# Double-buffered residual buffer X3, with the last batch's cross projection, residual add and third layer norm rescheduled

A Trainium2 kernel in raw Bass, reviewed for correctness before it was run.

## The reference

~~~python
import numpy as np
import jax
import jax.numpy as jnp
def _softmax(x, axis=-1):
    return jax.nn.softmax(x, axis=axis)
def _gelu(x):
    return jax.nn.gelu(x, approximate=True)
def _silu(x):
    return jax.nn.silu(x)
def _sigmoid(x):
    return jax.nn.sigmoid(x)
def _layernorm(x, axis=-1, eps=1e-05):
    m = jnp.mean(x, axis=axis, keepdims=True)
    v = jnp.var(x, axis=axis, keepdims=True)
    return (x - m) / jnp.sqrt(v + eps)
def _scatter_add(tgt, idx, src, axis=0):
    return tgt.at[idx].add(src)
def _segment_sum(src, seg, n):
    return jax.ops.segment_sum(src, seg, n)
kernel_name = 'mk_pixart_seq_d1_seqx_r4_846424'
def setup_inputs(seed: int=0):
    np.random.seed(seed)
    _w = jnp.asarray
    def _rec_inputs():
        import jax
        import jax.numpy as jnp
        _rk = jax.random.key(seed)
        x = -0.0002928 + 1 * jax.random.normal(jax.random.fold_in(_rk, 1), (32, 256, 256), jnp.float32)
        _lenS = 256 - jax.random.randint(jax.random.fold_in(_rk, 7), (32,), 0, max(1, 256 // 4) + 1, jnp.int32)
        _lenS2 = 256 - jax.random.randint(jax.random.fold_in(_rk, 8), (32,), 0, max(1, 256 // 4) + 1, jnp.int32)
        cond_1024 = 0.0061147 + 1.02565 * jax.random.normal(jax.random.fold_in(_rk, 11), (32, 256), jnp.float32)
        _ctx_1024P = jax.random.normal(jax.random.fold_in(_rk, 12), (32, 16, 256), jnp.float32)
        _ctx_1024c = jax.random.dirichlet(jax.random.fold_in(_rk, 512), 0.3 * jnp.ones((16,), jnp.float32), (32, 256))
        _ctx_1024t = jnp.einsum('bsk,bkd->bsd', _ctx_1024c, _ctx_1024P)
        _ctx_1024t = _ctx_1024t * jax.lax.rsqrt(jnp.mean(jnp.square(_ctx_1024t)) + 1e-12) * 0.953939
        ctx_1024 = -0.00265004 + 0.998804 * (_ctx_1024t + 0.3 * jax.random.normal(jax.random.fold_in(_rk, 612), (32, 256, 256), jnp.float32))
        return (x, cond_1024, ctx_1024)
    x, cond_1024, ctx_1024 = _rec_inputs()
    def _L0_xcond_setup():
        import jax, jax.numpy as jnp
        import numpy as np
        LN_EPS = 1e-06
        def _ln(x):
            mu = jnp.mean(x, axis=-1, keepdims=True)
            var = jnp.var(x, axis=-1, keepdims=True)
            return (x - mu) * jax.lax.rsqrt(var + LN_EPS)
        key = jax.random.key(seed)
        H, NH = (256, 16)
        B, N, S = (4, 256, 77)
        MLP = int(H * 4.0)
        ks = jax.random.split(key, 20)
        s = 1.0 / np.sqrt(H)
        return {'x': jax.random.normal(ks[0], (B, N, H), jnp.float32), 'c': jax.random.normal(ks[1], (B, H), jnp.float32), 'context': jax.random.normal(ks[2], (B, S, H), jnp.float32), 'W_mod': jax.random.normal(ks[3], (H, 6 * H), jnp.float32) * s, 'b_mod': jnp.zeros((6 * H,), jnp.float32), 'W_qkv': jax.random.normal(ks[4], (H, 3 * H), jnp.float32) * s, 'b_qkv': jnp.zeros((3 * H,), jnp.float32), 'W_proj': jax.random.normal(ks[5], (H, H), jnp.float32) * s, 'b_proj': jnp.zeros((H,), jnp.float32), 'W_qc': jax.random.normal(ks[6], (H, H), jnp.float32) * s, 'b_qc': jnp.zeros((H,), jnp.float32), 'W_kvc': jax.random.normal(ks[7], (H, 2 * H), jnp.float32) * s, 'b_kvc': jnp.zeros((2 * H,), jnp.float32), 'W_cproj': jax.random.normal(ks[8], (H, H), jnp.float32) * s, 'b_cproj': jnp.zeros((H,), jnp.float32), 'W_mlp1': jax.random.normal(ks[9], (H, MLP), jnp.float32) * s, 'b_mlp1': jnp.zeros((MLP,), jnp.float32), 'W_mlp2': jax.random.normal(ks[10], (MLP, H), jnp.float32) * (1.0 / np.sqrt(MLP)), 'b_mlp2': jnp.zeros((H,), jnp.float32)}
    _L0_xcond_all = _L0_xcond_setup()
    _L0_xcond_in = {k: v for k, v in _L0_xcond_all.items() if k in ('W_mod', 'b_mod', 'W_qkv', 'b_qkv', 'W_proj', 'b_proj', 'W_qc', 'b_qc', 'W_kvc', 'b_kvc', 'W_cproj', 'b_cproj', 'W_mlp1', 'b_mlp1', 'W_mlp2', 'b_mlp2')}
    del _L0_xcond_all
    return {'x': x, 'cond_1024': cond_1024, 'ctx_1024': ctx_1024, 'L0_xcond_W_mod': _L0_xcond_in['W_mod'], 'L0_xcond_b_mod': _L0_xcond_in['b_mod'], 'L0_xcond_W_qkv': _L0_xcond_in['W_qkv'], 'L0_xcond_b_qkv': _L0_xcond_in['b_qkv'], 'L0_xcond_W_proj': _L0_xcond_in['W_proj'], 'L0_xcond_b_proj': _L0_xcond_in['b_proj'], 'L0_xcond_W_qc': _L0_xcond_in['W_qc'], 'L0_xcond_b_qc': _L0_xcond_in['b_qc'], 'L0_xcond_W_kvc': _L0_xcond_in['W_kvc'], 'L0_xcond_b_kvc': _L0_xcond_in['b_kvc'], 'L0_xcond_W_cproj': _L0_xcond_in['W_cproj'], 'L0_xcond_b_cproj': _L0_xcond_in['b_cproj'], 'L0_xcond_W_mlp1': _L0_xcond_in['W_mlp1'], 'L0_xcond_b_mlp1': _L0_xcond_in['b_mlp1'], 'L0_xcond_W_mlp2': _L0_xcond_in['W_mlp2'], 'L0_xcond_b_mlp2': _L0_xcond_in['b_mlp2']}
def reference(x, cond_1024, ctx_1024, L0_xcond_W_mod, L0_xcond_b_mod, L0_xcond_W_qkv, L0_xcond_b_qkv, L0_xcond_W_proj, L0_xcond_b_proj, L0_xcond_W_qc, L0_xcond_b_qc, L0_xcond_W_kvc, L0_xcond_b_kvc, L0_xcond_W_cproj, L0_xcond_b_cproj, L0_xcond_W_mlp1, L0_xcond_b_mlp1, L0_xcond_W_mlp2, L0_xcond_b_mlp2):
    import jax
    import jax.numpy as jnp
    def _L0_xcond_ref(x, c, context, W_mod, b_mod, W_qkv, b_qkv, W_proj, b_proj, W_qc, b_qc, W_kvc, b_kvc, W_cproj, b_cproj, W_mlp1, b_mlp1, W_mlp2, b_mlp2):
        import jax, jax.numpy as jnp
        import numpy as np
        LN_EPS = 1e-06
        def _ln(x):
            mu = jnp.mean(x, axis=-1, keepdims=True)
            var = jnp.var(x, axis=-1, keepdims=True)
            return (x - mu) * jax.lax.rsqrt(var + LN_EPS)
        B, N, H = x.shape
        NH = 16
        hd = H // NH
        scale = hd ** (-0.5)
        c_proj = jax.nn.silu(c) @ W_mod + b_mod
        shift_a, scale_a, gate_a, shift_m, scale_m, gate_m = jnp.split(c_proj, 6, axis=-1)
        def modulate(t, shift, sc):
            return t * (1 + sc[:, None]) + shift[:, None]
        x_norm = modulate(_ln(x), shift_a, scale_a)
        qkv = x_norm @ W_qkv + b_qkv
        q, k, v = jnp.split(qkv, 3, axis=-1)
        q = q.reshape(B, N, NH, hd).transpose(0, 2, 1, 3)
        k = k.reshape(B, N, NH, hd).transpose(0, 2, 1, 3)
        v = v.reshape(B, N, NH, hd).transpose(0, 2, 1, 3)
        attn_w = jax.nn.softmax(jnp.einsum('bhqd,bhkd->bhqk', q, k) * scale, axis=-1)
        attn_out = jnp.einsum('bhqk,bhkd->bhqd', attn_w, v)
        attn_out = attn_out.transpose(0, 2, 1, 3).reshape(B, N, H)
        attn_out = attn_out @ W_proj + b_proj
        x = x + gate_a[:, None] * attn_out
        S = context.shape[1]
        q_c = _ln(x) @ W_qc + b_qc
        kv_c = _ln(context) @ W_kvc + b_kvc
        k_c, v_c = jnp.split(kv_c, 2, axis=-1)
        q_c = q_c.reshape(B, N, NH, hd).transpose(0, 2, 1, 3)
        k_c = k_c.reshape(B, S, NH, hd).transpose(0, 2, 1, 3)
        v_c = v_c.reshape(B, S, NH, hd).transpose(0, 2, 1, 3)
        c_attn_w = jax.nn.softmax(jnp.einsum('bhqd,bhsd->bhqs', q_c, k_c) * scale, axis=-1)
        c_attn_out = jnp.einsum('bhqs,bhsd->bhqd', c_attn_w, v_c)
        c_attn_out = c_attn_out.transpose(0, 2, 1, 3).reshape(B, N, H)
        c_attn_out = c_attn_out @ W_cproj + b_cproj
        x = x + c_attn_out
        x_norm2 = modulate(_ln(x), shift_m, scale_m)
        h = jax.nn.gelu(x_norm2 @ W_mlp1 + b_mlp1)
        h = h @ W_mlp2 + b_mlp2
        x = x + gate_m[:, None] * h
        return x
    x = _L0_xcond_ref(x, cond_1024, ctx_1024, L0_xcond_W_mod, L0_xcond_b_mod, L0_xcond_W_qkv, L0_xcond_b_qkv, L0_xcond_W_proj, L0_xcond_b_proj, L0_xcond_W_qc, L0_xcond_b_qc, L0_xcond_W_kvc, L0_xcond_b_kvc, L0_xcond_W_cproj, L0_xcond_b_cproj, L0_xcond_W_mlp1, L0_xcond_b_mlp1, L0_xcond_W_mlp2, L0_xcond_b_mlp2)
    return x
_drawn_inputs = setup_inputs
def setup_inputs(seed=0):
    import zlib
    import numpy as np
    out = dict(_drawn_inputs(seed))
    spreads = {'L0_xcond_b_mod': (0.0, 0.1),
     'L0_xcond_b_qkv': (0.0, 0.1),
     'L0_xcond_b_proj': (0.0, 0.1),
     'L0_xcond_b_qc': (0.0, 0.578),
     'L0_xcond_b_kvc': (0.0, 0.1),
     'L0_xcond_b_cproj': (0.0, 0.1),
     'L0_xcond_b_mlp1': (0.0, 0.1),
     'L0_xcond_b_mlp2': (0.0, 0.1)}
    factors = {}
    for name, (base, spread) in spreads.items():
        noise = np.random.default_rng([zlib.crc32(name.encode()), seed]).standard_normal(out[name].shape)
        drawn = base * np.exp(spread * noise) if base else spread * noise
        out[name] = jnp.asarray(drawn.astype(out[name].dtype))
    for name, factor in factors.items():
        out[name] = (out[name] * factor).astype(out[name].dtype)
    return out
~~~

## The kernel before

This version passed the check below.

Parts that the change does not touch are left out, as marked.

~~~python
from contextlib import ExitStack
import concourse.bass as bass
from concourse import mybir
F32 = mybir.dt.float32
F16 = mybir.dt.float16
ALU = mybir.AluOpType
ACT = mybir.ActivationFunctionType
AX_X = mybir.AxisListType.X
P = 128
LN_EPS = 1e-6
TILES = 16
SHIFT_UNIT = 64.0
PLAN = {
    "max_self": (0, 0, 0), "exp_self": (0, 1, 6), "max_cross": (2, 1, 0), "exp_cross": (3, 0, 6),
    "load_x": (-2, 1, 13), "ln1": (-1, 0, 0), "norm1": (-1, 0, 6), "t1": (-1, 0, 8), "t1_hi": (-1, 0, 9),
    "t1_lo": (-1, 0, 10), "q": (-1, 0, 14), "q_hi": (-1, 0, 15), "q_lo": (-1, 0, 15), "stack_q": (-1, 1, 5),
    "k": (-1, 1, 2), "k_hi": (-1, 1, 2), "k_lo": (-1, 1, 6), "stack_k": (-1, 1, 6), "v": (-1, 1, 11),
    "v_hi": (-1, 1, 11), "split_self": (0, 0, 15), "m_self": (0, 1, 1), "m_copy_self": (0, 1, 2),
    "o_gather_self": (1, 0, 11), "o_recip_self": (1, 0, 12), "r_out_self": (1, 0, 15), "r_back_self": (1, 1, 1),
    "o_norm_self": (1, 1, 1), "o_hi_self": (1, 1, 3), "o_lo_self": (1, 1, 4), "rows_a": (0, 1, 1),
    "xr": (0, 1, 13), "proj": (1, 1, 6), "x2": (1, 1, 9), "x2_add": (1, 1, 12), "ln2": (1, 1, 13),
    "norm2": (2, 0, 1), "t2": (2, 0, 2), "t2_hi": (2, 0, 2), "t2_lo": (2, 0, 3), "qc": (2, 0, 5),
# ... lines 23 to 26 left out
    "o_gather_cross": (3, 1, 11), "o_recip_cross": (3, 1, 12), "r_out_cross": (3, 1, 12),
    "r_back_cross": (3, 1, 14), "o_norm_cross": (4, 0, 3), "o_hi_cross": (4, 0, 3), "o_lo_cross": (4, 0, 4),
    "cproj": (4, 0, 7), "x3": (4, 0, 7), "ln3": (4, 0, 8), "norm3": (4, 0, 12), "rows_b": (4, 0, 1),
    "t3": (4, 0, 12), "t3_hi": (4, 0, 13), "t3_lo": (4, 0, 14), "xm": (4, 1, 3), "mlp1_0": (4, 1, 0),
    "mlp1_1": (4, 1, 0), "mlp1_2": (4, 1, 0), "mlp1_3": (4, 1, 0), "gelu": (4, 1, 0), "g_hi_0": (4, 1, 4),
    "g_hi_1": (4, 1, 4), "g_hi_2": (4, 1, 6), "g_hi_3": (4, 1, 8), "g_lo_0": (4, 1, 10), "g_lo_1": (4, 1, 10),
# ... lines 33 to 35 left out
BANK = {
    "m_self": 0, "m_cross": 2, "qc": 0, "cproj": 2, "tc": 1, "kc": 0, "t3": 0, "mlp1_0": 0, "mlp1_1": 2,
    "mlp1_2": 1, "mlp1_3": 2, "vc": 0, "t1": 2, "proj": 2, "mlp2": 1, "q": 2, "k": 1, "v": 1, "t2": 2,
}
AHEAD = {
    0: {"exp_self": -1, "load_x": 9, "ln1": 12, "norm1": 18, "t1": 8, "t1_hi": 8, "t1_lo": 8, "q": 8, "q_hi": 7,
        "q_lo": 7, "o_gather_self": 1, "o_recip_self": -1, "t2_hi": -1, "xc": 1, "normc": -2, "kc_hi": -1,
        "vc_hi": -5, "mlp2_0": 1, "store": -5},
    1: {"load_x": 8, "ln1": 8, "norm1": 8, "t1": 8, "t1_hi": 7, "t1_lo": 7, "q": 9, "q_hi": 10, "q_lo": 8,
        "k": 10, "r_out_self": 1, "r_back_self": 3, "o_norm_self": 3, "load_c": 3, "tc_hi": 2, "tc_lo": 1,
        "o_gather_cross": 1, "g_hi_1": -2, "g_lo_3": 1, "y": 1, "y_add": 1},
    2: {"m_self": 1, "tc": -3, "stack_kc": 5, "g_hi_3": 1, "g_lo_2": -5, "g_lo_3": -4, "mlp2_0": -2},
    28: {"mlp2_3": 2},
    29: {"t1": -1, "v": 1, "o_gather_cross": 1, "o_recip_cross": 2, "r_out_cross": -3, "r_back_cross": -1,
        "mlp1_0": -3, "mlp1_1": -3, "mlp1_2": -3, "mlp1_3": -3, "gelu": -3, "g_hi_0": 1, "g_hi_2": 1, "g_hi_3": 2,
        "g_lo_0": 5, "g_lo_1": 5, "g_lo_2": 5, "g_lo_3": 5, "y": 2, "y_add": 2, "store": 6},
    30: {"r_out_cross": -1, "xm": -6, "g_hi_0": -6, "g_hi_1": -6, "g_hi_2": -6, "g_hi_3": -6, "g_lo_0": -6,
        "g_lo_1": -6, "g_lo_2": -6, "g_lo_3": -5, "mlp2_0": -3, "mlp2_1": -1, "mlp2_2": -3, "mlp2_3": -3, "y": -1,
        "y_add": -1},
    31: {"max_cross": 2, "exp_cross": 8, "k": -1, "k_hi": -1, "r_back_self": 1, "qc_lo": 1, "normc": 4,
        "split_cross": 2, "m_cross": 3, "m_copy_cross": 4, "o_gather_cross": 7, "o_recip_cross": 8,
        "o_norm_cross": 2, "o_hi_cross": 2, "cproj": -4, "x3": -10, "ln3": -9, "norm3": -8, "t3": -8, "t3_hi": -8,
        "t3_lo": -8, "xm": -8, "mlp1_0": -8, "mlp1_1": -8, "mlp1_2": -8, "mlp1_3": -8, "gelu": -8, "g_hi_0": -4,
        "g_hi_1": -4, "g_hi_2": -2, "g_hi_3": -2, "g_lo_0": 2, "g_lo_1": 2, "g_lo_2": 2, "g_lo_3": 1, "mlp2_1": 1,
        "mlp2_2": 3, "mlp2_3": -4, "y": -2, "y_add": -2, "store": -1},
}
PE_ORDER = ("m_self", "m_cross", "qc", "cproj", "tc", "kc", "t3", "mlp1_0", "mlp1_1", "mlp1_2", "mlp1_3", "vc", "t1",
            "proj", "mlp2", "q", "k", "v", "t2")
AV_AFTER = 6
class Batch:
    def __init__(self, n):
        self.n, self.pair, self.u = n, n // 2, n % 2
def moment(step, n):
    lag, half, slot = PLAN[step]
    return ((n + lag) * 2 + half) * TILES + slot - AHEAD.get(n, {}).get(step, 0)
class Timeline:
    def __init__(self, batches, kinds):
        self.steps, self.max, self.exp, self.av = {}, {}, {}, {}
        for n in range(batches):
            b = Batch(n)
            for kind in kinds:
                for t in range(0, TILES, 2):
                    self.max[moment(f"max_{kind}", n) + t] = (kind, b, t)
# ... lines 79 to 92 left out
        self.tenant_before = {}
        for bank in set(BANK.values()):
            self.tenant_before.update({unit[1:]: before[1:] for unit, before in predecessors(
                (moment("mlp2_0" if u == "mlp2" else u, n), i, u, n)
                for i, u in enumerate(PE_ORDER) if BANK[u] == bank for n in range(batches)).items()})
        self.first = min(at for _, at in self.steps)
        self.last = max(max(at for _, at in self.steps), max(self.av))
def block_kernel(nc, x, cond, ctx_in, W_mod, b_mod, W_qkv, b_qkv, W_proj, b_proj, W_qc, b_qc, W_kvc, b_kvc,
                 W_cproj, b_cproj, W_mlp1, b_mlp1, W_mlp2, b_mlp2, out):
    NB, T, D = x.shape
    F = W_mlp1.shape[1]
    C, FC = D // P, F // P
    NH = 16
    HD = D // NH
    assert (NB, T, D, HD, C, FC) == (32, 256, 256, 16, 2, 8)
    PAIRS = NH // 2
    KINDS = ("self", "cross")
# ... lines 110 to 117 left out
    with ExitStack() as stack:
        def sb(name, shape, dt=F32):
            return stack.enter_context(nc.sbuf_tensor(name, shape, dt))
        def psum(name, banks):
            return stack.enter_context(nc.psum_tensor(name, [P, banks, 512], F32))
        def sem(name):
            return stack.enter_context(nc.semaphore(name))
        def sems(name):
            return [sem(f"{name}_{u}") for u in range(2)]
        max_ps, exp_ps, o_ps, dense_ps = psum("max_ps", 2), psum("exp_ps", 2), psum("o_ps", 1), psum("dense_ps", 3)
        w_shapes = {"qkv": (C, 3 * D), "proj": (C, D), "qc": (C, D), "kvc": (C, 2 * D), "cproj": (C, D),
                    "mlp1": (C, F), "mlp2": (FC, D)}
        w_dram = {"qkv": W_qkv, "proj": W_proj, "qc": W_qc, "kvc": W_kvc, "cproj": W_cproj,
                  "mlp1": W_mlp1, "mlp2": W_mlp2}
        w_hi = {n: sb(f"{n}_hi", [P, *s], F16) for n, s in w_shapes.items()}
        w_lo = {n: sb(f"{n}_lo", [P, *s], F16) for n, s in w_shapes.items()}
        ident = sb("ident", [P, P])
        ident16 = sb("ident16", [P, P], F16)
        neg_half = sb("neg_half", [P, 2])
        gelu_primer = sb("gelu_primer", [P, 1])
        bc_rows = sb("bc_rows", [P, D])
        cols_a_all = sb("cols_a_all", [P, NB, 6])
        cols_b_all = sb("cols_b_all", [P, NB, C + FC])
        cols_c = sb("cols_c", [P, 2 * C])
        X = sb("X", [P, 2, 2, D])
        Ctx = sb("Ctx", [P, 2, D])
        XR = sb("XR", [P, 2, D])
        X2 = sb("X2", [P, 2, 2, D])
        XC = sb("XC", [P, 2, 2, D])
        X3 = sb("X3", [P, 2, D])
        Y = sb("Y", [P, 2, D])
        LN = ("1", "2", "c", "3")
        xn = {k: sb(f"xn{k}", [P, 2, D]) for k in LN}
        stats = {k: sb(f"stats{k}", [P, 2, 6]) for k in LN}
        mv = {k: sb(f"mv{k}", [P, 2, 2]) for k in LN}
        ve = {k: sb(f"ve{k}", [P, 2]) for k in LN}
        nm = {k: sb(f"nm{k}", [P, 2]) for k in LN}
        rs = {k: sb(f"rs{k}", [P, 2]) for k in LN}
        xt = {k: sb(f"xt{k}", [P, 2, C, T], F16) for k in LN}
        rows_a = sb("rows_a", [P, 2, 2, D])
        rows_b = sb("rows_b", [P, 2, 2, D])
        split = {n: sb(f"split_{n}", [P, 2, C, T], F16) for n in ("q", "k", "qc", "kc")}
        q_stack = {k: sb(f"q_stack_{k}", [P, 2, PAIRS, T], F16) for k in KINDS}
        k_stack = {k: sb(f"k_stack_{k}", [P, 2, PAIRS, T], F16) for k in KINDS}
        V = {k: sb(f"V_{k}", [P, 2, 2, NH, 2 * HD]) for k in KINDS}
        mx = {k: sb(f"mx_{k}", [P, 2, 2, PAIRS]) for k in KINDS}
        mh_wide = {k: sb(f"mh_{k}", [P, P + 32], F16) for k in KINDS}
        mh = {k: mh_wide[k][:, 0:64].rearrange("p (q a s r) -> p q a s r", q=2, a=2, s=2) for k in KINDS}
        mt = {k: sb(f"mt_{k}", [32, T], F16) for k in KINDS}
        probs = sb("probs", [P, 8, 2 * T])
        o_sb = {k: sb(f"o_sb_{k}", [P, 2, C * T]) for k in KINDS}
# ... lines 169 to 173 left out
        G = sb("G", [P, FC, T])
        g_split = sb("g_split", [P, 2, FC, T], F16)
        def dram(name, shape, dt=F32):
            return nc.dram_tensor(name, shape, dt, kind="Internal").ap()
# ... lines 178 to 193 left out
        norm_step = {k: sem(f"norm_step_{k}") for k in LN}
        hi_done = {n: sem(f"hi_{n}") for n in ("t1", "t2", "tc", "t3", "q", "k", "qc", "kc")}
        g_hi, g_lo = sem("g_hi"), sem("g_lo")
        xr_done, xc_done, xm_done = sem("xr_done"), sem("xc_done"), sem("xm_done")
        x2_done, y_done, half_ready = sem("x2_done"), sem("y_done"), sem("half_ready")
        x_in, c_in, stored = sems("x_in"), sems("c_in"), sems("stored")
        rows_a_in, rows_b_in = sems("rows_a_in"), sems("rows_b_in")
# ... lines 201 to 209 left out
        LAST = NB - 1
        QKV_OF = {"q": "self", "k": "self", "qc": "cross", "kc": "cross"}
        STACK_DMAS = {"q": 6, "k": 6, "qc": 6, "kc": 6}
        PART = 3 * HD
# ... lines 214 to 224 left out
        stage = {"qkv": flat(probs)[:, 0:C * 3 * D], "proj": flat(probs)[:, C * 3 * D:C * 4 * D], "mlp1": flat(G),
                 "kvc": flat(o_sb["self"]), "qc": flat(o_n["self"]), "cproj": flat(o_n["cross"]),
                 "mlp2": g_split[:].rearrange("p s f t -> p (s f t)").bitcast(F32)}
        staged = {n: t.rearrange("p (k n) -> p k n", k=w_shapes[n][0]) for n, t in stage.items()}
        W_ORDER = ("qkv", "mlp1", "kvc", "proj", "qc", "cproj", "mlp2")
        EARLY_W = W_ORDER[:-1]
        w_wait = {"qkv": (0, 16), "mlp1": (1, 16), "kvc": (2, 64), "proj": (2, 64), "qc": (2, 64), "cproj": (2, 64),
                  "mlp2": (3, 16)}
        STACKED_COLS = {"qkv": [(0, HD ** -0.5), (D, 1.0)], "qc": [(0, HD ** -0.5)], "kvc": [(0, 1.0)]}
        PLAIN_COLS = {"qkv": slice(2 * D, 3 * D), "qc": None, "kvc": slice(D, 2 * D)}
# ... lines 235 to 247 left out
        MOD = room[0:NB, 0:6 * D]
# ... lines 249 to 254 left out
        room3, room4 = (t[:].rearrange("p u a b -> p (u a b)") for t in (X2, XC))
        b_rows = {n: room3[0:NB, i * D:(i + 1) * D] for i, n in enumerate(("v", "proj", "cproj", "mlp2"))}
        gb_a, gb_m, bc_row = (room4[0:NB, i * D:(i + 1) * D] for i in range(3))
        cT = sb("cT", [P, C, NB])
# ... lines 259 to 272 left out
        def _(sp):
# ... lines 274 to 289 left out
            for name in W_ORDER[4:]:
                load_weight(name)
            for name, src, start in (("v", b_qkv, 2 * D), ("proj", b_proj, 0), ("cproj", b_cproj, 0), ("mlp2", b_mlp2, 0)):
                nc.sync.dma_start(b_rows[name], bass.AP(tensor=src.tensor, offset=start, ap=[[0, NB], [1, D]])
                                  ).then_inc(late_in, 16)
# ... lines 295 to 322 left out
            def load_rows(b, dst, src, s):
                row = src[b.n:b.n + 1].rearrange("a r d -> a (r d)")
                nc.sync.dma_start(dst[:, b.u].rearrange("p r d -> p (r d)"), row.to_broadcast([P, 2 * D])
                                  ).then_inc(s[b.u], 16)
            def do_stack(b, n):
# ... lines 328 to 376 left out
            def store(b):
                if b.n == LAST:
                    for t in range(2):
                        sp_wait(y_done, b.n + 1 + t)
                        nc.sync.dma_start(out[b.n:b.n + 1, t * P:(t + 1) * P].rearrange("a p d -> p (a d)"), Y[:, t]
                                          ).then_inc(stored[b.u], 16)
                    return
                sp_wait(y_done, b.n + 1)
                nc.sync.dma_start(out[b.n:b.n + 1].rearrange("a (t p) d -> p (a t) d", p=P), Y[:]
                                  ).then_inc(stored[b.u], 16)
            def at(slot, due):
                if (b := due("load_x")):
                    load_x(b)
                if (b := due("rows_a")):
                    sp_wait(taken["proj"], b.n - 1)
                    load_rows(b, rows_a, rows_a_dram, rows_a_in)
                if (b := due("rows_b")):
                    sp_wait(taken["mlp2"], b.n - 1)
                    load_rows(b, rows_b, rows_b_dram, rows_b_in)
                if (b := due("load_c")):
                    load_c(b)
# ... lines 398 to 416 left out
        def _(pe):
# ... lines 418 to 572 left out
            def at(slot, due):
# ... lines 574 to 585 left out
                if (b := due("cproj")):
                    pe.wait_ge(ot_lo["cross"], b.n + 1)
                    tokens_out(b, "cproj", ot["cross"], "cproj", 0)
                if (b := due("tc")):
                    turn(b, "tc", "c")
                if (b := due("kc")):
                    pe.wait_ge(taken["tc"], b.n + 1)
                    features_out(b, "kc", xt["c"], "kvc", 0)
                if (b := due("t3")):
                    turn(b, "t3", "3")
                for i in range(4):
                    if (b := due(f"mlp1_{i}")):
                        pe.wait_ge(taken["t3"], b.n + 1)
                        features_out(b, f"mlp1_{i}", xt["3"], "mlp1", 2 * i * P)
                if (b := due("vc")):
# ... lines 601 to 620 left out
        def _(act):
# ... lines 622 to 633 left out
            def turn_hi(b, unit, k, scales):
# ... lines 635 to 637 left out
                if scales is None:
                    last = nc.scalar.activation(xt[k][:, 0].rearrange("p c t -> p (c t)"), bank(unit), ACT.Copy)
                else:
                    for c in range(C):
                        last = nc.scalar.activation(xt[k][:, 0, c], bank(unit)[:, c * T:(c + 1) * T], ACT.Copy,
                                                    scale=scales[c])
                last.then_inc(hi_done[unit], 1)
            def bank(unit):
                return dense_ps[:, BANK[unit]]
            def project_hi(b, n, biases):
                act.wait_ge(ready[n], b.n + 1)
                wait_dmas_before(act, stacked[n], b, STACK_DMAS[n])
                for c in range(C):
                    last = nc.scalar.activation(split[n][:, 1, c], bank(n)[:, c * T:(c + 1) * T], ACT.Identity,
                                                bias=biases[c])
                last.then_inc(hi_done[n], 1)
            def keep_values(b, unit, kind):
                act.wait_ge(ready[unit], b.n + 1)
                wait_count(act, av_done[kind], (b.n - 1) * 4)
                nc.scalar.activation(V[kind][:, b.u].rearrange("p t h (e n) -> p (t h) e n", n=2)[:, :, :, 0],
                                     bank(unit).rearrange("p (h e) -> p h e", e=HD), ACT.Copy).then_inc(taken[unit], 1)
            act.wait_ge(consts, 1)
            def gelu_hi(b, i):
# ... lines 661 to 664 left out
            def at(slot, due):
# ... lines 666 to 682 left out
                for kind in KINDS:
                    if (b := due(f"o_hi_{kind}")) and not (kind == "cross" and b.n == LAST):
                        act.wait_ge(o_mult[kind], b.n + 1)
                        wait_count(act, ready["proj" if kind == "self" else "cproj"], b.n)
                        nc.scalar.activation(ot[kind][:, 0], o_n[kind][:], ACT.Copy).then_inc(ot_hi[kind], 1)
                if (b := due("tc_hi")):
# ... lines 689 to 691 left out
                if (b := due("vc_hi")):
                    keep_values(b, "vc", "cross")
                if (b := due("t3_hi")):
                    if b.n == 0:
                        act.wait_ge(dve_set, 12)
                    turn_hi(b, "t3", "3", [cols_b_all[:, b.n, c:c + 1] for c in range(C)])
                if (b := due("gelu")):
                    nc.scalar.activation(gelu_primer[:], neg_half[:, 0:1], ACT.Gelu_apprx_tanh)
                    wait_count(act, g_lo, b.n * 4)
                    for i in range(4):
                        act.wait_ge(ready[f"mlp1_{i}"], b.n + 1)
                        for m in range(2):
                            f = 2 * i + m
                            last = nc.scalar.activation(G[:, f], bank(f"mlp1_{i}")[:, m * T:(m + 1) * T],
                                                        ACT.Gelu_apprx_tanh, bias=cols_b_all[:, b.n, C + f:C + f + 1])
                        last.then_inc(taken[f"mlp1_{i}"], 1)
# ... lines 708 to 726 left out
        def _(dve):
# ... lines 728 to 750 left out
            for i in range(3):
                last = nc.vector.tensor_tensor(MOD[:, i * 512:(i + 1) * 512], (max_ps, max_ps, exp_ps)[i][0:NB, i % 2],
                                               b_mod_rows[:, i * 512:(i + 1) * 512], ALU.add)
            last.then_inc(dve_set, 1)
            dve.wait_ge(pe_set, 3)
# ... lines 756 to 773 left out
            def late_setup():
# ... lines 775 to 785 left out
                dve.wait_ge(pe_set, 5)
                nc.vector.tensor_tensor(v_bias, max_ps[0:NB, 1, 0:D], b_rows["v"], ALU.add).then_inc(dve_set, 1)
                for m in range(FC):
                    nc.vector.tensor_scalar_add(cols_b_all[:, :, C + m], max_ps[:, 0, m * NB:(m + 1) * NB], b_m1_col[:, m:m + 1])
# ... lines 790 to 794 left out
                dve.wait_ge(pe_set, 8)
                nc.vector.tensor_tensor(bc_row, exp_ps[0:NB, 0, 0:D], b_rows["cproj"], ALU.add)
                nc.vector.tensor_tensor(gb_m, MOD[:, 5 * D:6 * D], b_rows["mlp2"], ALU.mult).then_inc(dve_set, 1)
                dve.wait_ge(pe_set, 9)
                then(nc.vector.tensor_tensor(gb_a, exp_ps[0:NB, 1, 0:D], b_rows["proj"], ALU.add))
                nc.vector.tensor_tensor(gb_a, gb_a, MOD[:, 2 * D:3 * D], ALU.mult).then_inc(dve_set, 1)
                dve.wait_ge(dve_set, 12)
            def bank(unit):
                return dense_ps[:, BANK[unit]]
            def statistics(b, k, src):
                for t in range(2):
                    last = nc.vector.bn_stats(stats[k][:, t], src[:, t])
# ... lines 807 to 812 left out
            def turn_lo(b, unit, k, scales):
                dve.wait_ge(hi_done[unit], b.n + 1)
                if scales is None:
                    last = nc.vector.tensor_tensor(xt[k][:, 1].rearrange("p c t -> p (c t)"), bank(unit),
                                                   xt[k][:, 0].rearrange("p c t -> p (c t)"), ALU.subtract)
                else:
                    for c in range(C):
                        last = nc.vector.scalar_tensor_tensor(out=xt[k][:, 1, c], in0=bank(unit)[:, c * T:(c + 1) * T],
                                                              scalar=scales[c], in1=xt[k][:, 0, c],
                                                              op0=ALU.mult, op1=ALU.subtract)
                last.then_inc(taken[unit], 1)
            def project_lo(b, n, biases):
                dve.wait_ge(hi_done[n], b.n + 1)
                for c in range(C):
                    last = nc.vector.scalar_tensor_tensor(out=split[n][:, 0, c], in0=bank(n)[:, c * T:(c + 1) * T],
                                                          scalar=biases[c], in1=split[n][:, 1, c],
                                                          op0=ALU.add, op1=ALU.subtract)
                last.then_inc(taken[n], 1)
            def split_maxima(b, kind):
# ... lines 832 to 839 left out
            def at(slot, due):
                for kind in KINDS:
                    if (b := due(f"split_{kind}")):
                        split_maxima(b, kind)
                    if (b := due(f"m_copy_{kind}")):
                        dve.wait_ge(ready[f"m_{kind}"], b.n + 1)
                        wait_dmas_before(dve, mrow_in[kind], b, 2)
                        nc.vector.tensor_copy(mt[kind][:], bank(f"m_{kind}")[0:32, 0:P].bitcast(F16)
                                              ).then_inc(taken[f"m_{kind}"], 1)
                if (m := line.max.get(slot)):
# ... lines 850 to 854 left out
                if (b := due("ln1")):
                    dve.wait_ge(x_in[b.u], dmas(b, 1))
                    statistics(b, "1", X[:, b.u])
                for kind in KINDS:
                    if (b := due(f"o_recip_{kind}")) and kind == "cross" and b.n == LAST:
                        dve.wait_ge(ready["cproj"], b.n)
                        for c in range(C):
                            dve.wait_ge((o_d_in, o_n_in)[c][kind][b.u], b.pair * 16 * (c + 1) + 16 * 4)
                            then(nc.vector.reciprocal(o_rb[kind][:, c], o_rb[kind][:, c]))
                            then(nc.vector.tensor_tensor(o_n[kind][:, c], o_n[kind][:, c], o_rb[kind][:, c], ALU.mult))
                            then(nc.vector.tensor_copy(ot[kind][:, 0, c], o_n[kind][:, c]))
                            last = nc.vector.tensor_tensor(ot[kind][:, 1, c], o_n[kind][:, c], ot[kind][:, 0, c], ALU.subtract)
                        last.then_inc(ot_lo[kind], 1)
                    elif b:
                        dve.wait_ge(o_d_in[kind][b.u], dmas(b, 1))
                        wait_dmas_before(dve, r_out[kind], b, 1)
                        nc.vector.reciprocal(o_r[kind][:], o_d[kind][:]).then_inc(o_recip[kind], 1)
                    if (b := due(f"o_lo_{kind}")) and not (kind == "cross" and b.n == LAST):
                        dve.wait_ge(ot_hi[kind], b.n + 1)
                        nc.vector.tensor_tensor(ot[kind][:, 1], o_n[kind][:], ot[kind][:, 0], ALU.subtract
                                                ).then_inc(ot_lo[kind], 1)
                if (b := due("x3")):
                    dve.wait_ge(ready["cproj"], b.n + 1)
                    dve.wait_ge(xc_done, b.n + 1)
                    wait_count(dve, y_done, b.n)
                    nc.vector.tensor_tensor(X3[:].rearrange("p t d -> p (t d)"), bank("cproj"),
                                            XC[:, b.u].rearrange("p t d -> p (t d)"), ALU.add).then_inc(taken["cproj"], 1)
                if (b := due("ln3")):
                    dve.wait_ge(taken["cproj"], b.n + 1)
                    statistics(b, "3", X3)
                if (b := due("tc_lo")):
                    turn_lo(b, "tc", "c", None)
                if (b := due("kc_lo")):
                    project_lo(b, "kc", [cols_c[:, C + c:C + c + 1] for c in range(C)])
                if (b := due("t3_lo")):
                    turn_lo(b, "t3", "3", [cols_b_all[:, b.n, c:c + 1] for c in range(C)])
                if (b := due("x2")):
                    dve.wait_ge(ready["proj"], b.n + 1)
                    dve.wait_ge(rows_a_in[b.u], dmas(b, 1))
                    wait_count(dve, xc_done, b.n - 1)
                    nc.vector.tensor_tensor(X2[:, b.u], bank("proj").rearrange("p (t d) -> p t d", t=2),
                                            rows_a[:, b.u, 0:1].to_broadcast([P, 2, D]), ALU.mult).then_inc(taken["proj"], 1)
                if (b := due("ln2")):
                    dve.wait_ge(x2_done, b.n + 1)
                    statistics(b, "2", X2[:, b.u])
                if (b := due("t1_lo")):
                    turn_lo(b, "t1", "1", [cols_a_all[:, b.n, 4 + c:5 + c] for c in range(C)])
                if (b := due("q_lo")):
                    project_lo(b, "q", [cols_a_all[:, b.n, c:c + 1] for c in range(C)])
                if (b := due("k_lo")):
                    project_lo(b, "k", [cols_a_all[:, b.n, C + c:C + c + 1] for c in range(C)])
                if (b := due("y")) and b.n == LAST:
                    dve.wait_ge(rows_b_in[b.u], dmas(b, 1))
                    wait_dmas_before(dve, stored, b, 1)
                    dve.wait_ge(xm_done, b.n + 1)
                    for t in range(2):
                        dve.wait_ge(half_ready if t == 0 else ready["mlp2"], 1 if t == 0 else b.n + 1)
                        then(nc.vector.tensor_tensor(Y[:, t], (bank("mlp2") if t == 0 else max_ps[:, 0])[:, t * D:(t + 1) * D], rows_b[:, b.u, 0], ALU.mult))
                        nc.vector.tensor_tensor(Y[:, t], Y[:, t], X3[:, t], ALU.add).then_inc(y_done, 1)
                elif b:
                    dve.wait_ge(ready["mlp2"], b.n + 1)
                    dve.wait_ge(rows_b_in[b.u], dmas(b, 1))
                    wait_dmas_before(dve, stored, b, 1)
                    nc.vector.tensor_tensor(Y[:], bank("mlp2").rearrange("p (t d) -> p t d", t=2),
                                            rows_b[:, b.u, 0:1].to_broadcast([P, 2, D]), ALU.mult).then_inc(taken["mlp2"], 1)
                for i in range(4):
                    if (b := due(f"g_hi_{i}")) and b.n >= LAST - 1:
                        dve.wait_ge(taken[f"mlp1_{i}"], b.n + 1)
                        if i == 0:
                            dve.wait_ge(ready["mlp2"], b.n)
                            dve.wait_ge(g_hi, b.n * 4)
                            dve.wait_ge(g_lo, b.n * 4)
                        nc.vector.tensor_copy(g_split[:, 0, 2 * i:2 * i + 2], G[:, 2 * i:2 * i + 2]).then_inc(g_hi, 1)
                    if (b := due(f"g_lo_{i}")) and b.n >= LAST - 1:
                        dve.wait_ge(g_hi, b.n * 4 + i + 1)
                        nc.vector.tensor_tensor(g_split[:, 1, 2 * i:2 * i + 2], G[:, 2 * i:2 * i + 2],
                                                g_split[:, 0, 2 * i:2 * i + 2], ALU.subtract).then_inc(g_lo, 1)
                if (b := due("t2_lo")):
                    turn_lo(b, "t2", "2", None)
                if (b := due("qc_lo")):
                    project_lo(b, "qc", [cols_c[:, c:c + 1] for c in range(C)])
                if (b := due("lnc")):
                    dve.wait_ge(c_in[b.u], dmas(b, 1))
                    statistics(b, "c", Ctx)
            slots(at, late_setup)
        @block.gpsimd
        def _(pool):
            nc.gpsimd.memset(ident[:], 0.0).then_inc(ident_zero, 1)
            pool.wait_ge(ident_zero, 1)
            nc.gpsimd.affine_select(out=ident[:], in_=ident[:], compare_op=ALU.not_equal, fill=1.0, base=0,
                                    pattern=[[-1, P]], channel_multiplier=1).then_inc(ident_made, 1)
            pool.wait_ge(ident_made, 1)
            nc.gpsimd.tensor_copy(ident16[:], ident[:])
            nc.gpsimd.memset(neg_half[:], -0.5)
            nc.gpsimd.memset(k_stack["self"][:], SHIFT_UNIT).then_inc(zeroed, 1)
            pool.wait_ge(pe_set, 2)
            for kind in KINDS:
                last = nc.gpsimd.memset(V[kind][:], 1.0)
            last.then_inc(consts, 1)
            def late_setup():
                pool.wait_ge(w_hi_done, len(W_ORDER))
                nc.gpsimd.tensor_tensor(w_lo["mlp2"][:], staged["mlp2"], w_hi["mlp2"][:], ALU.subtract).then_inc(consts, 1)
            def last_setup():
                pool.wait_ge(sp_set, 16 * 6)
                nc.gpsimd.memset(k_stack["cross"][:], SHIFT_UNIT).then_inc(consts, 1)
            def normalise(b, k, src):
                pool.wait_ge(mv_done[k], b.n + 1)
                nc.gpsimd.tensor_scalar(ve[k][:], mv[k][:, :, 1], LN_EPS, 1.0, ALU.add, ALU.mult).then_inc(norm_step[k], 1)
                nc.gpsimd.tensor_scalar(nm[k][:], mv[k][:, :, 0], -1.0, 0.0, ALU.mult, ALU.add)
                pool.wait_ge(norm_step[k], b.n * 3 + 1)
                nc.gpsimd.tensor_tensor(rs[k][:], ve[k][:], neg_half[:], ALU.pow).then_inc(norm_step[k], 1)
                pool.wait_ge(norm_step[k], b.n * 3 + 2)
                unit = {"1": "t1", "2": "t2", "c": "tc", "3": "t3"}[k]
                wait_count(pool, ready[unit], b.n)
                for t in range(2):
                    last = nc.gpsimd.tensor_scalar(xn[k][:, t], src[:, t], nm[k][:, t:t + 1], rs[k][:, t:t + 1],
                                                   ALU.add, ALU.mult)
                last.then_inc(norm_step[k], 1)
            def at(slot, due):
                for kind in KINDS:
                    if (b := due(f"o_norm_{kind}")) and not (kind == "cross" and b.n == LAST):
                        pool.wait_ge(o_n_in[kind][b.u], dmas(b, 2))
                        pool.wait_ge(o_rb_in[kind][b.u], dmas(b, 2))
                        nc.gpsimd.tensor_tensor(o_n[kind][:], o_n[kind][:], o_rb[kind][:], ALU.mult).then_inc(o_mult[kind], 1)
                if (b := due("norm1")):
                    normalise(b, "1", X[:, b.u])
                if (b := due("xr")):
                    pool.wait_ge(rows_a_in[b.u], dmas(b, 1))
                    wait_count(pool, x2_done, b.n)
                    nc.gpsimd.tensor_tensor(XR[:], X[:, b.u], rows_a[:, b.u, 1:2].to_broadcast([P, 2, D]), ALU.add
                                            ).then_inc(xr_done, 1)
                if (b := due("x2_add")):
                    pool.wait_ge(taken["proj"], b.n + 1)
                    pool.wait_ge(xr_done, b.n + 1)
                    nc.gpsimd.tensor_tensor(X2[:, b.u], X2[:, b.u], XR[:], ALU.add).then_inc(x2_done, 1)
                if (b := due("xc")):
                    pool.wait_ge(x2_done, b.n + 1)
                    wait_count(pool, taken["cproj"], b.n - 1)
                    nc.gpsimd.tensor_tensor(XC[:, b.u], X2[:, b.u],
                                            bc_rows[:].rearrange("p (a d) -> p a d", a=1).to_broadcast([P, 2, D]), ALU.add
                                            ).then_inc(xc_done, 1)
                if (b := due("xm")):
                    pool.wait_ge(taken["cproj"], b.n + 1)
                    pool.wait_ge(rows_b_in[b.u], dmas(b, 1))
                    pool.wait_ge(norm_step["3"], b.n * 3 + 3)
                    nc.gpsimd.tensor_tensor(X3[:], X3[:], rows_b[:, b.u, 1:2].to_broadcast([P, 2, D]), ALU.add
                                            ).then_inc(xm_done, 1)
                if (b := due("norm3")):
                    normalise(b, "3", X3)
                if (b := due("y_add")) and b.n < LAST:
                    pool.wait_ge(taken["mlp2"], b.n + 1)
                    pool.wait_ge(xm_done, b.n + 1)
                    nc.gpsimd.tensor_tensor(Y[:], Y[:], X3[:], ALU.add).then_inc(y_done, 1)
                for i in range(4):
                    if (b := due(f"g_lo_{i}")) and b.n < LAST - 1:
                        pool.wait_ge(g_hi, b.n * 4 + i + 1)
                        nc.gpsimd.tensor_tensor(g_split[:, 1, 2 * i:2 * i + 2], G[:, 2 * i:2 * i + 2],
                                                g_split[:, 0, 2 * i:2 * i + 2], ALU.subtract).then_inc(g_lo, 1)
                if (b := due("norm2")):
                    normalise(b, "2", X2[:, b.u])
                if (b := due("normc")):
                    normalise(b, "c", Ctx)
            slots(at, late_setup, last_setup)
_INS = ["x", "cond_1024", "ctx_1024"] + [f"L0_xcond_{n}" for n in (
    "W_mod", "b_mod", "W_qkv", "b_qkv", "W_proj", "b_proj", "W_qc", "b_qc", "W_kvc", "b_kvc",
    "W_cproj", "b_cproj", "W_mlp1", "b_mlp1", "W_mlp2", "b_mlp2")]
def kernel(**inputs):
    import numpy as np
    import concourse.bacc as bacc
    from concourse.bass_utils import run_bass_kernel_spmd
    nc = bacc.Bacc("TRN2", target_bir_lowering=False, num_devices=1)
    arrays, args = {}, []
    for name in _INS:
        a = np.ascontiguousarray(inputs[name])
        arrays[f"in_{name}"] = a
        args.append(nc.dram_tensor(f"in_{name}", a.shape, mybir.dt.from_np(a.dtype), kind="ExternalInput").ap())
    args.append(nc.dram_tensor("out_x", inputs["x"].shape, F32, kind="ExternalOutput").ap())
# ... lines 1032 to 1034 left out
~~~

## The change

The residual after cross attention, `X3`, gets one slot per batch parity, so a batch can write its residual while the previous batch is still finishing its MLP and output add. The wait in `x3` is relaxed by one batch to match, and every reader of `X3` indexes `b.u`. With that freedom the tail is shortened: for batch 31, `cproj`, `x3`, `ln3` and `norm3` move 12 to 18 slots earlier, into the time when batch 30's MLP is running.

~~~diff
--- before.py
+++ after.py
@@ -53,9 +53,9 @@
         "g_lo_1": -6, "g_lo_2": -6, "g_lo_3": -5, "mlp2_0": -3, "mlp2_1": -1, "mlp2_2": -3, "mlp2_3": -3, "y": -1,
         "y_add": -1},
     31: {"max_cross": 2, "exp_cross": 8, "k": -1, "k_hi": -1, "r_back_self": 1, "qc_lo": 1, "normc": 4,
         "split_cross": 2, "m_cross": 3, "m_copy_cross": 4, "o_gather_cross": 7, "o_recip_cross": 8,
-        "o_norm_cross": 2, "o_hi_cross": 2, "cproj": -4, "x3": -10, "ln3": -9, "norm3": -8, "t3": -8, "t3_hi": -8,
+        "o_norm_cross": 2, "o_hi_cross": 2, "cproj": 8, "x3": 6, "ln3": 7, "norm3": 10, "t3": -8, "t3_hi": -8,
         "t3_lo": -8, "xm": -8, "mlp1_0": -8, "mlp1_1": -8, "mlp1_2": -8, "mlp1_3": -8, "gelu": -8, "g_hi_0": -4,
         "g_hi_1": -4, "g_hi_2": -2, "g_hi_3": -2, "g_lo_0": 2, "g_lo_1": 2, "g_lo_2": 2, "g_lo_3": 1, "mlp2_1": 1,
         "mlp2_2": 3, "mlp2_3": -4, "y": -2, "y_add": -2, "store": -1},
 }
@@ -143,9 +143,9 @@
         Ctx = sb("Ctx", [P, 2, D])
         XR = sb("XR", [P, 2, D])
         X2 = sb("X2", [P, 2, 2, D])
         XC = sb("XC", [P, 2, 2, D])
-        X3 = sb("X3", [P, 2, D])
+        X3 = sb("X3", [P, 2, 2, D])
         Y = sb("Y", [P, 2, D])
         LN = ("1", "2", "c", "3")
         xn = {k: sb(f"xn{k}", [P, 2, D]) for k in LN}
         stats = {k: sb(f"stats{k}", [P, 2, 6]) for k in LN}
@@ -875,14 +875,14 @@
                                                 ).then_inc(ot_lo[kind], 1)
                 if (b := due("x3")):
                     dve.wait_ge(ready["cproj"], b.n + 1)
                     dve.wait_ge(xc_done, b.n + 1)
-                    wait_count(dve, y_done, b.n)
-                    nc.vector.tensor_tensor(X3[:].rearrange("p t d -> p (t d)"), bank("cproj"),
+                    wait_count(dve, y_done, b.n - 1)
+                    nc.vector.tensor_tensor(X3[:, b.u].rearrange("p t d -> p (t d)"), bank("cproj"),
                                             XC[:, b.u].rearrange("p t d -> p (t d)"), ALU.add).then_inc(taken["cproj"], 1)
                 if (b := due("ln3")):
                     dve.wait_ge(taken["cproj"], b.n + 1)
-                    statistics(b, "3", X3)
+                    statistics(b, "3", X3[:, b.u])
                 if (b := due("tc_lo")):
                     turn_lo(b, "tc", "c", None)
                 if (b := due("kc_lo")):
                     project_lo(b, "kc", [cols_c[:, C + c:C + c + 1] for c in range(C)])
@@ -909,9 +909,9 @@
                     dve.wait_ge(xm_done, b.n + 1)
                     for t in range(2):
                         dve.wait_ge(half_ready if t == 0 else ready["mlp2"], 1 if t == 0 else b.n + 1)
                         then(nc.vector.tensor_tensor(Y[:, t], (bank("mlp2") if t == 0 else max_ps[:, 0])[:, t * D:(t + 1) * D], rows_b[:, b.u, 0], ALU.mult))
-                        nc.vector.tensor_tensor(Y[:, t], Y[:, t], X3[:, t], ALU.add).then_inc(y_done, 1)
+                        nc.vector.tensor_tensor(Y[:, t], Y[:, t], X3[:, b.u, t], ALU.add).then_inc(y_done, 1)
                 elif b:
                     dve.wait_ge(ready["mlp2"], b.n + 1)
                     dve.wait_ge(rows_b_in[b.u], dmas(b, 1))
                     wait_dmas_before(dve, stored, b, 1)
@@ -996,16 +996,16 @@
                 if (b := due("xm")):
                     pool.wait_ge(taken["cproj"], b.n + 1)
                     pool.wait_ge(rows_b_in[b.u], dmas(b, 1))
                     pool.wait_ge(norm_step["3"], b.n * 3 + 3)
-                    nc.gpsimd.tensor_tensor(X3[:], X3[:], rows_b[:, b.u, 1:2].to_broadcast([P, 2, D]), ALU.add
+                    nc.gpsimd.tensor_tensor(X3[:, b.u], X3[:, b.u], rows_b[:, b.u, 1:2].to_broadcast([P, 2, D]), ALU.add
                                             ).then_inc(xm_done, 1)
                 if (b := due("norm3")):
-                    normalise(b, "3", X3)
+                    normalise(b, "3", X3[:, b.u])
                 if (b := due("y_add")) and b.n < LAST:
                     pool.wait_ge(taken["mlp2"], b.n + 1)
                     pool.wait_ge(xm_done, b.n + 1)
-                    nc.gpsimd.tensor_tensor(Y[:], Y[:], X3[:], ALU.add).then_inc(y_done, 1)
+                    nc.gpsimd.tensor_tensor(Y[:], Y[:], X3[:, b.u], ALU.add).then_inc(y_done, 1)
                 for i in range(4):
                     if (b := due(f"g_lo_{i}")) and b.n < LAST - 1:
                         pool.wait_ge(g_hi, b.n * 4 + i + 1)
                         nc.gpsimd.tensor_tensor(g_split[:, 1, 2 * i:2 * i + 2], G[:, 2 * i:2 * i + 2],
~~~

## The check

The check is the build for the chip, then a run in the instruction-level simulator with its race detector on. The run must end, and the outputs must be finite and agree with the reference within bounds. The ways it can end:

A. it passes
B. a data race: two accesses to the same memory (SBUF, PSUM or DRAM) that nothing orders, a PSUM bank conflict among them
C. a semaphore race: a wait that different increments can meet, or an increment or clear that is not ordered with a wait and can change what the wait sees
D. deadlock or hang: instructions wait on each other for ever, whether the build finds the cycle, the simulator stops, or the run times out
E. NaN or inf turns up in an output or on the way
F. wrong values: finite, but they differ from the reference by more than the check allows
G. a read of memory that was never written or still holds another tile's data, or an access out of bounds
H. the build refuses the kernel: no space, an operand or instruction that the hardware rules do not allow, or a check of the builder such as low-precision accumulation
I. the chip stops the program with an error

## The review, before the run

**X3 slot reuse.** `x3` of batch b writes `X3[:, b.u]`, last used by batch b-2. The readers of b-2 are `ln3`, `norm3`, `xm` and `y_add`. `xm` waits `norm_step["3"]` at `b.n * 3 + 3`, and `y_add` waits `xm_done`, so `y_add` of b-2 comes after all of them. It makes `y_done` equal b-1, which is what `wait_count(dve, y_done, b.n - 1)` asks for. Batch 31 waits for 30, meaning `y_add` of batch 29. For batches 0 and 1 the count is not positive; `xc_done` already uses the same form. All visible uses of `X3` carry `b.u`, including `X3[:, b.u, t]` in the last `y`. The `[P, 2, D]` views match those already taken from `X2[:, b.u]`.

**What the old wait also covered.** It ordered `ln3` of b after `norm3` of b-1, which protected the single `mv["3"]`, `ve`, `nm` and `rs`.
- That order must now come from `statistics`, whose tail is not shown.
- The same helper serves `ln1`, where X is double-buffered and no visible wait ties `ln1` of b to `norm1` of b-1. The passing version therefore needs a wait inside the helper, and "3" inherits it.
- `xn["3"]` is guarded by `wait_count(pool, ready[unit], b.n)`.

**y_done increments.** Pool supplies 1 to 31 and DVE supplies 32 and 33. DVE no longer waits for 31 in `x3`. The last `y` still waits `wait_dmas_before(dve, stored, b, 1)`. Y is a single buffer, so this must mean batch 30's store, which itself waits for `y_done` 31. The increments stay ordered, and the same path protects Y.

**Slots of batch 31.**
- `cproj` moves 1131→1119.
- `x3` moves 1137→1121.
- `ln3` moves 1137→1121, after `x3` in code order.
- `norm3` moves 1140→1122.
- Batch 30's instances are at 1095, 1095, 1096 and 1100, so no step collides.

**PSUM bank 2.** The neighbours of `cproj` 31 are `mlp1_3` of batch 30 at 1104 and `mlp1_1` of batch 31 at 1144. `m_cross`, `proj`, `q`, `t1` and `t2` of batch 31 are earlier. The tenant order does not change, and `tenant_before` is computed from the moments. PE waits for the gelu read, and `mlp1_1` waits for `taken["cproj"]`.

**Deadlock.** PE at 1119 needs `ot_lo["cross"]` from DVE slot 1108 and the gelu of slot 1104. DVE at 1121 needs PE 1119, and `xc_done` is long past. Pool at 1122 needs DVE 1121 and `t3` of batch 30 from slot 1100. Pool's `xm` of batch 30 is at 1113, before it; `y_add` 30 must stay behind it without feeding it.

The doubtful edge is batch 30's MLP split, which DVE performs. `g_hi_0..3` fall at 1114, 1114, 1116 and 1118, and `g_lo_0` and `g_lo_1` at 1120, all before `x3`. Where `g_lo_2` and `g_lo_3` land depends on hidden rows. A cycle would need one of these to come after `x3` on DVE, and an `mlp2` piece of batch 30 that waits for it to come before `cproj` on PE. That is unlikely, but the rows are hidden.

**Other orderings.** `xm` of 31 at 1147 waits for `norm_step` 96. `XC` reuse still waits `taken["cproj"]`. Reuse of `X2` by DVE waits for `xc_done`; the read by `norm2` is also ordered through `t2_lo`, whose chain runs back to `norm2`. The `rows_b` load waits are unchanged.

**Space.** X3 grows by 2 KiB per partition. The visible tensors plus likely hidden ones come to about 191 KiB before the change; the Trainium skill's SBUF page gives about 208 KiB usable on trn2. A hidden alias of `X3` with a three-axis rearrange would break the build, but none is visible.

**Numerics.** The arithmetic and the operands are the same.

**Least trust:** PE order around 1119 against batch 30's `mlp2` pieces, then the hidden body of `statistics`.

Chances: A 86%, B 4%, C 1%, D 5%, E 0.5%, F 1%, G 0.5%, H 1.5%, I 0.5%.

Forecast: A.

## The result

The version passed the check. It also gave the right result on a Trainium2 chip.

## Which parts matter

Each of these was run through the same check:

- the change without its part at lines 879 to 880 (from `wait_count(dve, y_done, b.n)`) of the kernel before: was refused by the build ("ValueError: Input dims and shape must have the same length. input_dims = [["p"], ["t"], ["d"]], input_shape = [128, 2, 2, 256] /   line 726, in block_kernel: @block.vector /   line 939, in _: slots(at, late_setup)")
- the change without its part at lines 913 to 913 (from `nc.vector.tensor_tensor(Y[:, t], Y[:, t], X3[:, t], ALU.add).then_inc(`) of the kernel before: was refused by the build ("AssertionError: tensor_tensor free size mismatch: AP[0] has 256 elements per partition, AP[2] has 512 elements per partition /   line 726, in block_kernel: @block.vector /   line 939, in _: slots(at, late_setup)")
- the change without its part at lines 1000 to 1007 (from `nc.gpsimd.tensor_tensor(X3[:], X3[:], rows_b[:, b.u, 1:2].to_broadcast`) of the kernel before: was refused by the build ("AssertionError: tensor_scalar free size mismatch: AP[0] has 256 elements per partition, AP[1] has 512 elements per partition /   line 1017, in _: slots(at, late_setup, last_setup) /   line 117, in slots: at(slot, lambda step: line.steps.get((step, slot)))")

## Why

The change holds because three pieces agree: a second `X3` slot, a wait relaxed by exactly one batch, and earlier slots for batch 31 that need both.

**Slot reuse.** `X3[:, b.u]` was last used by batch b-2.
- `xm` waits `norm_step["3"]` at `b.n * 3 + 3`, and `y_add` waits `xm_done`, so `y_add` is the last user of a slot.
- `y_add` of b-2 brings `y_done` to b-1, which `wait_count(dve, y_done, b.n - 1)` requires. For batch 31 that is 30, reached by `y_add` of batch 29.
- A wait of `b.n - 2` would by itself no longer cover `y_add` of b-2; whether another chain would still order the two was not tested.
- The relaxed wait and the new slots with a single `X3` would let batch 31 write over the residual that `y_add` of batch 30 still needs (not run).

**The wait had to move with the schedule.** The new slots put `x3` of batch 31 at 1127 - 6 = 1121.
- Under the old `wait_count(dve, y_done, b.n)`, DVE would wait there for `y_done` 31, made by `y_add` of batch 30, which waits for `taken["mlp2"]` from DVE's own `y` of batch 30.
- That `y` waits `ready["mlp2"]`. If `mlp2` reads the low halves, as it must, `y` cannot precede DVE's `g_lo_0` of batch 30 at 1120. In `at`, `y` stands before `g_lo` and after `x3`, so it comes after `x3` at 1121 in code order.
- DVE would then wait for its own later instruction. By the code this is a hang; it was not run.

**Single `mv["3"]`, `nm` and `rs`.** The old wait also placed `norm3` of b-1 before `ln3` of b. DVE's program order still does.
- `t3_lo` of b-1 precedes `ln3` of b: for batch 31, 1102 before 1121; for the others, 26 slots apart.
- `t3_lo` waits `hi_done["t3"]`, which comes from ScalarE's copy of a transpose of `xn["3"]`, the output of `norm3`. Some of those bodies are left out, but the data needs that chain.

**Bank 2 and PE order.** `cproj` of 31 at 1119 lies between `mlp1_3` of 30 at 1104 and `mlp1_1` of 31 at 1144, so the tenant order is unchanged and `tenant_before` is recomputed from the moments. Its input `ot_lo["cross"]` comes from DVE's `o_recip_cross` at 1108, earlier in DVE order than `x3`. `norm3` at 1122 needs `ready["t3"]` at 31, from PE slot 1100. The pass shows that none of this closed a cycle with batch 30's `mlp2` pieces.

**Indices.** With `X3` at `[P, 2, 2, D]`, three old forms cannot build.
- Without the part at 879 to 880, the rearrange met `[128, 2, 2, 256]`.
- Without line 913, `AP[2] has 512 elements per partition` against 256.
- Without 1000 to 1007, `tensor_scalar` failed the same way.

These runs show that each of those three parts holds an edit that the new shape requires; the third stopped at a `tensor_scalar` of `norm3`, before `xm` or `y_add` was tried. They say nothing about synchronisation: the first reverts wait and index together and stops in the build. A reader with the wrong parity, such as `X3[:, 0]`, has legal sizes and would not be caught this way (not run).

**Not settled.** No run left out the wait, the new slots or the `ln3` edit alone. The rest of `statistics` and the bodies of PE's `mlp2` and `wait_count` are left out. No time was reported, so any gain is unknown.

## On a chip

This version also gave the right result on a Trainium2 chip, so correctness there rests on that reported run. What stays open is the time: the SBUF page says GpSimd operations that read SBUF and VectorE operations with two SBUF inputs contend for a shared port, and nothing shown measures how the earlier batch 31 steps fare beside batch 30's GpSimd work.

## The review in hindsight

The forecast was right. The deciding step was the count that `y_add` of b-2 "makes `y_done` equal b-1", together with the check that every reader of that slot comes before that `y_add`. The slot numbers for batch 31 and the bank 2 neighbours also hold.

One argument was weaker than it looked. On the single `mv["3"]` and its companions the review said "That order must now come from `statistics`", and concluded that the passing version needs a wait inside the helper. That does not follow. DVE runs `t3_lo` of b-1 before `ln3` of b, and `t3_lo` waits on a chain that goes back to `norm3` of b-1. The review used the same kind of chain for `X2` through `t2_lo`; applying it here would have closed the doubt without the left-out helper. The same holds for `ln1`, through `t1_lo`.

It also did not show that the relaxed wait was necessary: with the old count, `x3` of batch 31 at 1121 would wait for a later DVE instruction of batch 30. The remaining doubt, PE order around 1119, was named and depended on rows left out above.

## What to carry to other kernels

When a buffer gains a second slot and a wait is loosened by one trip, recount the semaphore against the last reader of the slot being reused, then list everything else the old wait ordered and find another chain for each item. An engine's own program order, followed through a wait it has already passed, can supply that chain. A new axis makes some forgotten indices fail in the build, as three runs here show, but those refusals are no evidence about the waits.
